# A change to a kernel

A Trainium2 kernel in raw Bass for eight cores. Each change is traced through the code before it is run; then its result is given, and at the end why.

## The inputs

From the reference program:

~~~python
kernel_name = 'mk_adj_ffn_d2_adj_r2_12b235'
~~~

The reference program's inputs, by name, type and shape, before any split over the cores:

~~~text
x: float32 [2048, 128]
adj: int32 [2048, 2048]
L0_gnn_Wq: float32 [128, 128]
L0_gnn_bq: float32 [128]
L0_gnn_Wk: float32 [128, 128]
L0_gnn_bk: float32 [128]
L0_gnn_Wv: float32 [128, 128]
L0_gnn_bv: float32 [128]
L0_ffn_router_w: float32 [8, 128]
L0_ffn_w1: float32 [8, 128, 128]
L0_ffn_b1: float32 [8, 128]
L0_ffn_w2: float32 [8, 128, 128]
L0_ffn_b2: float32 [8, 128]
L1_gnn_W: float32 [128, 128]
L1_gnn_a: float32 [256, 1]
L1_ffn_Wg: float32 [128, 8]
L1_ffn_bg: float32 [8]
L1_ffn_bias: float32 [8]
L1_ffn_W1: float32 [8, 128, 256]
L1_ffn_b1: float32 [8, 256]
L1_ffn_W2: float32 [8, 256, 128]
L1_ffn_b2: float32 [8, 128]
~~~

## The kernel

This version passes the check below. Parts that the changes do not touch are left out, as marked.

~~~python
import numpy as np
import concourse.bass as bass
from concourse import mybir
from contextlib import ExitStack
P = 128
N = 2048
D = 128
TILES = N // P
GROUP = 4
GROUPS = TILES // GROUP
PAIR = 2
GW = GROUP * P
CHUNKS = N // GW
EXPERTS = 8
WSCALE = 64.0
MASKED = -9.0e15
# ... lines 17 to 25 stand in the diff
    ctx = ExitStack()
    with ctx:
        def sb(name, shape, dt=f32):
            return ctx.enter_context(nc.sbuf_tensor(name, shape, dt))
        def sem(name):
            return ctx.enter_context(nc.semaphore(name))
# ... lines 32 to 42 left out
        pT = sb("pT", [P, 2, TILES, PAIR * P])
# ... lines 44 to 48 left out
        oT = sb("oT", [P, GW])
# ... lines 50 to 53 left out
        ident = sb("ident", [P, P])
# ... lines 55 to 64 left out
        w2a = sb("w2a", [P, EXPERTS, D])
        w1b_raw = sb("w1b_raw", [P, EXPERTS * 2 * D])
        w1b = sb("w1b", [P, 2, EXPERTS * 2 * D], f16)
        w2b = sb("w2b", [P, EXPERTS * 2 * D])
        bq = sb("bq", [P, 1])
        bqs = sb("bqs", [P, 1])
        bk = sb("bk", [P, 1])
# ... lines 72 to 78 stand in the diff
        acol = sb("acol", [P, 2])
        wT = raw[:, 12 * D:13 * D]
        w_acol = sb("w_acol", [P, 2])
        w_arep = sb("w_arep", [P, P])
        wa_col = sb("wa_col", [P, 2, 1], f16)
# ... lines 84 to 92 left out
        gates = sb("gates", [P, TILES, EXPERTS])
        gate_slot = sb("gate_slot", [P, GROUP, EXPERTS])
        gt = {n: sb(f"gt_{n}", [P, GROUP, EXPERTS])
              for n in ("logit", "w1", "first", "rest", "w2", "second")}
        gm = {n: sb(f"gm_{n}", [P, GROUP]) for n in ("max", "at1", "max2", "at2", "sum", "e2", "gate1", "gate2")}
        cT = sb("cT", [EXPERTS, GW])
# ... lines 99 to 105 stand in the diff
        rest_loaded = sem("rest_loaded")
        late_w_loaded = sem("late_w_loaded")
        w1b_hi, w1b_lo = sem("w1b_hi"), sem("w1b_lo")
        split_hi = sem("split_hi")
        split_lo = sem("split_lo")
        bias_made = sem("bias_made")
# ... lines 112 to 115 left out
        def held(eng, *waits):
            for s, n in waits:
                need(eng, s, n)
        class NormChain:
            def __init__(self, name):
                self.stats = sb(f"{name}_stats", [P, GROUP, 6])
# ... lines 122 to 132 stand in the diff
                self.lo_done = sem(f"{name}_lo_done")
        SPLIT3 = ((0, 0), (1, 0), (0, 1))
        pre = NormChain("pre")
        post = NormChain("post")
        att_neg = post.xn
        def norm_stats(dve, ch, i, g, *ready, tiles=GROUP):
            held(dve, (ch.aggregated, GROUP * i), *ready)
            for u in range(tiles):
                dve.bn_stats(ch.stats[:, u, :], x[:, GROUP * g + u, :]).then_inc(ch.stats_done, 1)
            held(dve, (ch.stats_done, GROUP * i + tiles),
                 (ch.centred, GROUP * i), (ch.var_done, i))
            for u in range(tiles):
                dve.bn_aggr(ch.mv[:, u, :], ch.stats[:, u, :]).then_inc(ch.aggregated, 1)
        def norm_rstd(gp, ch, i, tiles=GROUP):
            held(gp, (ch.aggregated, GROUP * i + tiles), (ch.rstd_done, i))
            gp.tensor_scalar(ch.var[:, 0:tiles], ch.mv[:, 0:tiles, 1], EPS, None, ALU.add).then_inc(ch.var_done, 1)
            held(gp, (ch.var_done, i + 1), (ch.centred, GROUP * i))
            gp.tensor_tensor(ch.rstd[:, 0:tiles], ch.var[:, 0:tiles], minus_half[:, 0:tiles], ALU.pow).then_inc(ch.rstd_done, 1)
        def norm_centre_dve(dve, ch, i, g, tiles=GROUP):
            held(dve, (ch.rstd_done, i + 1), (ch.turned, i))
# ... lines 153 to 158 stand in the diff
                mm = pe.transpose(bank[b][:, u * P:(u + 1) * P], ch.xn[:, u, :], ident[:, :])
            mm.then_inc(ch.turned, 1)
        def norm_hi(act, ch, i, g, b, tiles=GROUP):
            held(act, (ch.turned, i + 1))
            act.activation(xT[:, g, 0, 0:tiles * P], bank[b][:, 0:tiles * P], ACT.Copy).then_inc(ch.hi_done, 1)
        def norm_lo(dve, ch, i, g, b, tiles=GROUP):
            held(dve, (ch.hi_done, i + 1))
            cols = slice(0, tiles * P)
            dve.tensor_tensor(xT[:, g, 1, cols], bank[b][:, cols], xT[:, g, 0, cols], ALU.subtract)\
               .then_inc(ch.lo_done, 1)
# ... lines 169 to 171 left out
        q_ready, k_ready, v_ready = sem("q_ready"), sem("k_ready"), sem("v_ready")
        q_float, k_float = sem("q_float"), sem("k_float")
        q_hi, k_hi = sem("q_hi"), sem("k_hi")
        q_lo, k_lo, v_done = sem("q_lo"), sem("k_lo"), sem("v_done")
        v_hi, v_lo = sem("v_hi"), sem("v_lo")
        QSCALE = float(D) ** -0.5
        QKV_BANKS = ((0, 1, 2), (3, 6, 7))
        def tiles_in(g):
            return range(GROUP * g, GROUP * g + GROUP)
        def first_stats_dve(dve, g):
            dve.wait_ge(x_loaded[g], 16)
            for n in tiles_in(g):
                dve.bn_stats(first["stats"][:, n, :], x[:, n, :]).then_inc(post.stats_done, 1)
# ... lines 185 to 187 left out
        def first_rstd_gp(gp, g):
            mine = slice(GROUP * g, GROUP * (g + 1))
# ... lines 190 to 193 left out
            gp.tensor_tensor(first["rstd"][:, mine], first["var"][:, mine], minus_half[:, :], ALU.pow)\
# ... lines 195 to 200 left out
                dve.tensor_scalar(first_xn[g % 2][:, n % GROUP, :], x[:, n, :], first["mv"][:, n, 0:1],
                                  first["rstd"][:, n:n + 1], ALU.subtract, ALU.mult).then_inc(post.centred, 1)
        def first_turn_pe(pe, g):
# ... lines 204 to 206 left out
            for u in range(GROUP):
                mm = pe.transpose(bank[4 + g % 2][:, u * P:(u + 1) * P], first_xn[g % 2][:, u, :], ident[:, :])
# ... lines 209 to 339 left out
        def spill(eng, who, A, g, u, quarters=range(QUARTERS)):
            n, pair = GROUP * g + u, 2 * g + u // 2
            for q in quarters:
                src = bank[4 + q % 2][:, :].rearrange("p (j i) -> p j i", i=P)
                keys, rows = slice(4 * q, 4 * q + 4), slice((u % 2) * P, (u % 2 + 1) * P)
# ... lines 345 to 358 left out
        def values_pe(pe, A, pair, w, part, parts):
# ... lines 360 to 362 left out
            for j in range(part * step, part * step + step):
                for n, (s, t) in enumerate(SPLIT3):
                    mm = pe.matmul(bank[6 + w][:, 0:PAIR * P], v16[:, j, s, :], pT16[:, w, j, t, :],
# ... lines 366 to 372 left out
        def turn_back_pe(pe, A, pair, w):
            held(pe, (A.s["out_copied"], pair + 1))
            for t in range(PAIR):
                mm = pe.transpose(bank[6 + w][:, t * P:(t + 1) * P],
                                  oT[:, (PAIR * w + t) * P:(PAIR * w + t + 1) * P], ident[:, :])
            mm.then_inc(A.s["out_turned"], 1)
        def pair_x(pair):
            return x[:, bass.ts(pair, PAIR), :]
        def elu_act(act, A, pair, w):
            held(act, (A.s["out_turned"], pair + 1), (A.s["inverted"], PAIR * (pair + 1)), (A.s["x_done"], pair - 1))
            for t in range(PAIR):
                turned, share = bank[6 + w][:, t * P:(t + 1) * P], rinv_of(PAIR * pair + t)
                act.activation(att[:, PAIR * w + t, :], turned, ACT.Relu, scale=share)
                act.activation(att_neg[:, PAIR * w + t, :], turned, ACT.Exp, scale=share).then_inc(A.s["normed"], 1)
        def elu_dve(dve, A, pair, w):
            held(dve, (A.s["normed"], PAIR * (pair + 1)))
            mine = slice(PAIR * w, PAIR * w + PAIR)
            dve.scalar_tensor_tensor(pair_x(pair), att_neg[:, mine, :], 1.0, pair_x(pair), ALU.min, ALU.add)\
               .then_inc(A.s["added"], 1)
            held(dve, (A.s["added"], pair + 1))
            dve.scalar_tensor_tensor(pair_x(pair), att[:, mine, :], -1.0, pair_x(pair), ALU.add, ALU.add)\
               .then_inc(A.s["x_done"], 1)
# ... lines 395 to 400 stand in the diff
            gw = (g0, g1)[layer]
            for u in range(tiles):
                for n, (s, t) in enumerate(SPLIT3):
                    mm = pe.matmul(bank[b][:, u * EXPERTS:(u + 1) * EXPERTS],
                                   xT[:, g, s, u * P:(u + 1) * P], gw[:, t, :], start=n == 0, stop=n == 2)
            mm.then_inc(logits_ready, 1)
        def wide(t, tiles):
            return t[:, 0:tiles].unsqueeze(2).broadcast_to([P, tiles, EXPERTS])
        def gate_dve(dve, layer, i, g, b, k, tiles=GROUP):
# ... lines 410 to 412 left out
            def after(steps, *others):
                held(dve, (gate_step, GATE_STEPS * i + steps), *others)
# ... lines 415 to 461 left out
            elif k == 14:
                after(13)
                ins = dve.tensor_tensor(M["gate2"], M["e2"], M["gate1"], ALU.mult)
            elif k == 15:
                after(13)
                ins = dve.tensor_tensor(T["first"], T["first"], wide(gm["gate1"], tiles), ALU.mult)
            elif k == 16:
# ... lines 469 to 510 stand in the diff
            held(pe, (pre.lo_done, i + 1), (fired, m + 1 - HIDDEN_BANKS))
            for n, (s, t) in enumerate(SPLIT3):
                mm = pe.matmul(bank[b][:, :], w1a[:, s, e, :], xT[:, g, t, :], start=n == 0, stop=n == 2)
            mm.then_inc(hidden, 1)
        def fire_act(act, g, e):
            m = EXPERTS * g + e
# ... lines 517 to 566 stand in the diff
        def w_a_dve(dve):
            dve.wait_ge(w_a_ready, 1)
            dve.tensor_copy(w_acol[:, :], bank[6][:, 0:2]).then_inc(w_a_copied, 1)
            dve.wait_ge(w_a_copied, 1)
            dve.tensor_scalar(w_arep[:, :], ident[:, :], 0.0, w_acol[:, 1:2], ALU.mult, ALU.add).then_inc(w_a_rep, 1)
        def b_pe(pe, g):
            held(pe, (post.lo_done, GROUPS + g + 1))
            for n, (s, t) in enumerate(SPLIT3):
                mm = pe.matmul(bank[6][:, :], wa_rep[:, s, :], xT[:, g, t, :], start=n == 0, stop=n == 2)
            mm.then_inc(b_ready, 1)
# ... lines 577 to 582 left out
        def wh_pe(pe, g):
            held(pe, (a_done, 1), (b_done, 2 * (g + 1)))
            for u in range(GROUP):
                for n, (s, t) in enumerate(SPLIT3):
                    mm = pe.matmul(bank[6][:, u * P:(u + 1) * P], xT[:, g, s, u * P:(u + 1) * P],
                                   wa[:, t, :], start=n == 0, stop=n == 2)
            mm.then_inc(wh_ready, 1)
# ... lines 590 to 593 left out
        def a_pe(pe):
            held(pe, (b_done, 2))
            for u in range(OWN):
                for n, (s, t) in enumerate(SPLIT3):
                    mm = pe.matmul(bank[6][:, u:u + 1], xT[:, 0, s, u * P:(u + 1) * P], wa_col[:, t, :],
# ... lines 599 to 621 left out
        FIRST_BANK, PRE_BANK, POST_BANK = 3, 7, 6
# ... lines 623 to 625 left out
        def attention_pe(pe):
# ... lines 627 to 634 left out
            for g in range(GROUPS):
                last = g == GROUPS - 1
# ... lines 637 to 657 left out
            values_pe(pe, A, pairs - 1, 1, 1, 4)
            hidden_pe(pe, 0, 0, 2)
# ... lines 660 to 673 stand in the diff
                last = g == GROUPS - 1
                for u in range(GROUP):
                    pair, w, there = before(g, u, 2)
                    if not (last and u + 1 >= GROUP):
# ... lines 678 to 684 left out
                    if last and u == GROUP - 1:
                        norm_lo(dve, pre, i, 0, FIRST_BANK)
                    spill(dve, "dve", A, g, u, (2, 3))
# ... lines 688 to 704 stand in the diff
            split_act(act, early_splits[LOADED:])
            for g in range(GROUPS):
                last = g == GROUPS - 1
                for u in range(GROUP):
# ... lines 709 to 719 left out
                    if last and u == 0:
                        act.wait_ge(late_w_loaded, 32)
                        act.activation(w1b[:, 0, :], w1b_raw[:, :], ACT.Copy, scale=WSCALE).then_inc(w1b_hi, 1)
            pairs = TILES // PAIR
            out_act(act, A, pairs - 2, 0)
            for e in range(3):
# ... lines 726 to 739 stand in the diff
        def post_at(g):
            return POST_AT_LAST if g == LAST else POST_AT
        def experts_pe(pe, g):
            for e in range(EXPERTS + 1):
                if g < LAST and e == PRE_AT["turn"]:
# ... lines 745 to 762 stand in the diff
            if e == when["turn"]:
                post_turn_pe(pe, j)
            if e == when["b"]:
# ... lines 766 to 768 left out
            if e == when["wh"]:
                wh_pe(pe, j)
        def experts_act(act, g):
# ... lines 772 to 781 stand in the diff
                if g > 0:
                    post_act(act, g - 1, e, post_at(g))
                if e + AHEAD < EXPERTS and not begun(g, e + AHEAD):
# ... lines 785 to 791 stand in the diff
                norm_hi(act, post, GROUPS + j, j, POST_BANK)
            if e == when["b"]:
                b_act(act, j)
            if j == 0 and e == when["a"]:
                a_act(act)
# ... lines 797 to 824 stand in the diff
                    dve.scalar_tensor_tensor(w1b[:, 1, half], w1b_raw[:, half], WSCALE, w1b[:, 0, half],
                                             ALU.mult, ALU.subtract).then_inc(w1b_lo, 1)
                if g == 0 and e == LATE_ELU_AT + 1:
# ... lines 828 to 833 left out
        own = {k: sem(f"own_{k}") for k in (
# ... lines 835 to 837 left out
        OWN_W = OWN * P
        OWN_OUT_BANKS = 3
        OWN_BIAS_BANK = 6
        I1 = GROUPS
        FRONT, BACK = range(CHUNKS - 1), range(CHUNKS - 1, CHUNKS)
        OWN_STEPS = [(u, q) for part in (FRONT, BACK) for u in range(OWN) for q in part]
        TURN_BANKS = (0, 1, 5)
        OUT_BANKS = ((2, 3), (4, 7))
# ... lines 846 to 923 left out
        def own_values_pe(pe, part, u):
            chunks = (FRONT, BACK)[part]
            held(pe, (wh_done, chunks.stop))
            for q in chunks:
                held(pe, own_spilled(OWN_STEPS.index((u, q))))
                for t in tiles_in(q):
                    mm = pe.matmul(bank[OUT_BANKS[part][u]][:, 0:D], pT[:, 0, t, u * P:(u + 1) * P], v[:, t, :],
# ... lines 931 to 952 left out
        def own_hidden_pe(pe, e):
            b = e % 3
            held(pe, (pre.lo_done, I1 + 1), (own["fired"], 2 * (e - 2)))
            for k in range(2):
                for n, (s, t) in enumerate(SPLIT3):
                    mm = pe.matmul(bank[b][:, k * OWN_W:(k + 1) * OWN_W], w1b[:, s, (2 * e + k) * P:(2 * e + k + 1) * P],
                                   xT[:, 0, t, 0:OWN_W], start=n == 0, stop=n == 2)
                mm.then_inc(own["hidden"], 1)
        def own_fire_act(act, e):
            for k in range(2):
                m = 2 * e + k
                held(act, (own["hidden"], 2 * (e + 1)))
                act.activation(own_hid[m], bank[e % 3][:, k * OWN_W:(k + 1) * OWN_W], ACT.Relu,
                               bias=b1b[:, m:m + 1], scale=1.0 / WSCALE).then_inc(own["fired"], 1)
        def own_mix_pe(pe, e):
            b = 3 + e % OWN_OUT_BANKS
            held(pe, (own["fired"], 2 * (e + 1)), (own["weighed_in"], OWN * (e + 1 - OWN_OUT_BANKS)))
            for u in range(OWN):
                for k in range(2):
                    m = 2 * e + k
                    mm = pe.matmul(bank[b][:, u * P:(u + 1) * P], own_hid[m][:, u * P:(u + 1) * P],
                                   w2b[:, m * D:(m + 1) * D], start=k == 0, stop=k == 1)
# ... lines 975 to 981 stand in the diff
                   .then_inc(own["weighed_in"], 1)
        block = ctx.enter_context(nc.Block())
        @block.sync
        def _(sp):
            for t in range(GROUPS):
                sp.dma_start(x[:, GROUP * t:GROUP * t + GROUP, :],
                             a["x"][GW * t:GW * (t + 1), :].rearrange("(u p) d -> p u d", p=P)).then_inc(x_loaded[t], 16)
            A = at[0]
            adj_load(sp, A, 0, 0)
            adj_load(sp, A, 0, 1)
# ... lines 992 to 1000 stand in the diff
                adj_load(sp, A, n // GROUP, n % GROUP)
            sp.dma_start(w1b_raw[:, :], a["w1b"]).then_inc(late_w_loaded, 16)
            sp.dma_start(w2b[:, :], a["w2b"]).then_inc(late_w_loaded, 16)
            sp.wait_ge(own["weighed_in"], OWN * EXPERTS)
            stored = sem("stored")
            sp.dma_start(out.rearrange("(u p) d -> p u d", p=P), x[:, 0:OWN, :]).then_inc(stored, 16)
            sp.wait_ge(stored, 16)
        @block.gpsimd
        def _(gp):
            gp.memset(minus_half[:, :], -0.5).then_inc(consts_made, 1)
            gp.memset(ident[:, :], 0.0).then_inc(consts_made, 1)
            for e in range(EXPERTS):
# ... lines 1013 to 1020 stand in the diff
            q_lo_gp(gp, 0)
            for g in range(1, GROUPS):
# ... lines 1023 to 1027 left out
            for g in range(GROUPS):
                v_lo_gp(gp, g)
# ... lines 1030 to 1052 stand in the diff
        def _(act):
            for dst, name in ((w_raw, "wqkv"), (bq[:, :], "bq"), (bk[:, :], "bk")):
                act.dma_start(dst, a[name]).then_inc(qkv_w_loaded, 16)
# ... lines 1056 to 1064 left out
            for g in range(GROUPS):
                v_hi_act(act, g)
# ... lines 1067 to 1072 stand in the diff
            own_spill(act, "act", 2)
            b_act(act, LAST)
# ... lines 1075 to 1083 left out
                own_elu_act(act, u)
            norm_hi(act, pre, I1, 0, PRE_BANK, tiles=OWN)
# ... lines 1086 to 1092 stand in the diff
            first_turn_pe(pe, 0)
            first_turn_pe(pe, 1)
# ... lines 1095 to 1097 left out
                if g + 2 < GROUPS:
                    first_turn_pe(pe, g + 2)
# ... lines 1100 to 1105 stand in the diff
            own_turn_pe(pe, 2)
            b_pe(pe, LAST)
# ... lines 1108 to 1116 left out
            norm_turn(pe, pre, I1, PRE_BANK, (own["normed"], OWN), tiles=OWN)
            gates_pe(pe, 1, I1, 0, PRE_BANK, tiles=OWN)
            pe.wait_ge(w1b_lo, 2)
            for e in range(3):
# ... lines 1121 to 1129 stand in the diff
        @block.vector
        def _(dve):
# ... lines 1132 to 1137 left out
            dve.tensor_scalar(bqs[:, :], bq[:, :], QSCALE, None, ALU.mult).then_inc(bias_made, 1)
# ... lines 1139 to 1148 left out
                    mask_dve(dve, at[0], 0, g)
                v_dve(dve, g)
# ... lines 1151 to 1159 stand in the diff
            own_scores_dve(dve, LAST)
            own_max_dve(dve, 1)
# ... lines 1162 to 1171 left out
            norm_stats(dve, pre, I1, 0, (own["x_done"], OWN), tiles=OWN)
            norm_centre_dve(dve, pre, I1, 0, tiles=OWN)
            norm_lo(dve, pre, I1, 0, PRE_BANK, tiles=OWN)
            for k in range(GATE_STEPS + 1):
# ... lines 1176 to 1183 stand in the diff
    from concourse import mybir
    import concourse.bacc as bacc
# ... lines 1186 to 1210 left out
    n, rows = i["x"].shape[0], i["x"].shape[0] // CORES
# ... lines 1212 to 1225 left out
~~~

## The check

Each version is built for the chip and then run in the instruction-level simulator with its race detector on. The run must end, and the outputs must be finite and agree with the reference within bounds. A version can fail by a data race, a semaphore race, a deadlock, NaN or inf, wrong values, a read of memory that it has not written, or a refusal by the build. The simulator fills memory that was never written with NaN and refuses most reads of bytes that still belong to an earlier tile. The race detector takes semaphore waits and drains, with what follows from them, as order. Queue order serves between TensorE's matmuls and transposes, except in the row-tile case below; on another engine it does not order a compute instruction's write after an earlier compute instruction's read, whatever the distance. It also counts as data races, when nothing orders them, two engines on one PSUM bank and 32-partition quadrant, reads included; two matmuls from different row tiles of one tiling mode into one bank and quadrant; and two Pool instructions in which different Q7 cores both read or both write the same 16 partitions, the cores being counted from each operand's start partition. A wait on an engine's compute instruction covers its earlier compute instructions. Most reads of SBUF or PSUM bytes last written under another tensor's name are refused, padding included.

## Change 1, to the kernel above

~~~diff
--- before.py
+++ after.py
@@ -17,9 +17,11 @@
 SLOPE = 0.2
 EPS = 1e-5
 H_RING = 8
+QUAD = 32
+TERMS = 3
+TALL = QUAD * TERMS
 OWN = 2
 CORES = TILES // OWN
-Y_RING = 4
 def two_layer_graph_moe(nc, a, out):
     f32, f16, bf16, i32 = mybir.dt.float32, mybir.dt.float16, mybir.dt.bfloat16, mybir.dt.int32
     ALU, ACT, AX = mybir.AluOpType, mybir.ActivationFunctionType, mybir.AxisListType
@@ -72,7 +74,14 @@
         bvb = sb("bvb", [P, D])
         b1a = sb("b1a", [P, EXPERTS])
         b1b = sb("b1b", [P, 2 * EXPERTS])
-        b2a = sb("b2a", [EXPERTS, D])
+        b2a = sb("b2a", [TALL, D])
+        b2_split = sb("b2_split", [TALL, 2, D], f16)
+        ident16 = sb("ident16", [P, P], f16)
+        pick_row = sb("pick_row", [TALL, EXPERTS])
+        pick = sb("pick", [TALL, EXPERTS, P], f16)
+        gate_terms = sb("gate_terms", [P, GROUP, TALL], f16)
+        gate_rest = sb("gate_rest", [P, GROUP, EXPERTS])
+        gate_rows = sb("gate_rows", [TALL, 2, GW], f16)
         b2b = sb("b2b", [EXPERTS, D])
         gbias = sb("gbias", [P, EXPERTS])
         gbias2 = sb("gbias2", [P, EXPERTS])
@@ -99,7 +108,7 @@
         bank = [ctx.enter_context(nc.psum_tensor(f"bank{i}", [P, GW], f32)) for i in range(8)]
         def tiles_of(b):
             return bank[b][:, :].rearrange("p (u d) -> p u d", d=D)
-        consts_made = sem("consts_made")
+        consts_made, terms_made = sem("consts_made"), sem("terms_made")
         x_loaded = [sem(f"x_loaded{g}") for g in range(GROUPS)]
         qkv_w_loaded = sem("qkv_w_loaded")
         w1a_loaded = sem("w1a_loaded")
@@ -122,11 +131,13 @@
                 self.mv = sb(f"{name}_mv", [P, GROUP, 2])
                 self.var = sb(f"{name}_var", [P, GROUP])
                 self.rstd = sb(f"{name}_rstd", [P, GROUP])
+                self.neg = sb(f"{name}_neg", [P, GROUP])
                 self.xn = sb(f"{name}_xn", [P, GROUP, D])
                 self.stats_done = sem(f"{name}_stats_done")
                 self.aggregated = sem(f"{name}_aggregated")
                 self.var_done = sem(f"{name}_var_done")
                 self.rstd_done = sem(f"{name}_rstd_done")
+                self.negated = sem(f"{name}_negated")
                 self.centred = sem(f"{name}_centred")
                 self.turned = sem(f"{name}_turned")
                 self.hi_done = sem(f"{name}_hi_done")
@@ -153,6 +164,14 @@
             for u in range(tiles):
                 dve.tensor_scalar(ch.xn[:, u, :], x[:, GROUP * g + u, :], ch.mv[:, u, 0:1],
                                   ch.rstd[:, u:u + 1], ALU.subtract, ALU.mult).then_inc(ch.centred, 1)
+        def norm_centre_gp(gp, ch, i, j, g):
+            held(gp, (ch.rstd_done, i + 1), (ch.negated, j + 1), (ch.turned, i), (skip_added, g if ch is pre else 0))
+            for u in range(GROUP):
+                gp.tensor_scalar(ch.xn[:, u, :], x[:, GROUP * g + u, :], ch.neg[:, u:u + 1],
+                                 ch.rstd[:, u:u + 1], ALU.add, ALU.mult).then_inc(ch.centred, 1)
+        def norm_neg_gp(gp, ch, i, j):
+            held(gp, (ch.aggregated, GROUP * (i + 1)), (ch.centred, GROUP * i))
+            gp.tensor_scalar(ch.neg[:, :], ch.mv[:, :, 0], -1.0, None, ALU.mult).then_inc(ch.negated, 1)
         def norm_turn(pe, ch, i, b, *bank_free, tiles=GROUP):
             held(pe, (ch.centred, GROUP * i + tiles), *bank_free)
             for u in range(tiles):
@@ -395,6 +414,9 @@
         logits_ready, gate_step, gate_exp = sem("logits_ready"), sem("gate_step"), sem("gate_exp")
         ct_ready, ct_copied, b2_ready, b2_added = sem("ct_ready"), sem("ct_copied"), sem("b2_ready"), sem("b2_added")
         gates_kept, skip_added = sem("gates_kept"), sem("skip_added")
+        gate_cut, terms_turned, rows_copied = sem("gate_cut"), sem("terms_turned"), sem("rows_copied")
+        spread, out_added, b2_hi, b2_lo = sem("spread"), sem("out_added"), sem("b2_hi"), sem("b2_lo")
+        TERMS_STEPS = 4
         GATE_STEPS = 18
         def gates_pe(pe, layer, i, g, b, tiles=GROUP):
             held(pe, (pre.lo_done, i + 1))
@@ -469,42 +491,71 @@
                 after(15)
                 ins = dve.tensor_tensor(T["second"], T["second"], wide(gm["gate2"], tiles), ALU.mult)
             elif k == 17:
-                after(17, (ct_ready, i))
+                after(17, (gate_cut, TERMS_STEPS * min(i, GROUPS)))
                 ins = dve.tensor_tensor(gate_slot[:, 0:tiles, :], T["first"], T["second"], ALU.add)
             else:
-                after(18, (gates_kept, i))
+                after(18)
                 dve.tensor_copy(gates[:, GROUP * g:GROUP * g + tiles, :], gate_slot[:, 0:tiles, :]).then_inc(gates_kept, 1)
                 return
             ins.then_inc(gate_step, 1)
         def gate_exp_gp(gp, i, tiles=GROUP):
             held(gp, (gate_step, GATE_STEPS * i + 8))
             gp.tensor_tensor(gm["e2"][:, 0:tiles], euler[:, 0:tiles], gm["max2"][:, 0:tiles], ALU.pow).then_inc(gate_exp, 1)
-        def bias2_turn_pe(pe, i, b, tiles=GROUP):
-            held(pe, (gate_step, GATE_STEPS * (i + 1)), (b2_added, i))
+        def gate_term(k):
+            return gate_terms[:, :, QUAD * k:QUAD * k + EXPERTS]
+        def gate_cut_dve(dve, i):
+            held(dve, (gate_step, GATE_STEPS * (i + 1)), (terms_turned, i), (terms_made, 1))
+            dve.tensor_copy(gate_term(0), gate_slot[:, :, :]).then_inc(gate_cut, 1)
+            held(dve, (gate_cut, TERMS_STEPS * i + 1))
+            dve.tensor_tensor(gate_rest[:, :, :], gate_slot[:, :, :], gate_term(0), ALU.subtract).then_inc(gate_cut, 1)
+            held(dve, (gate_cut, TERMS_STEPS * i + 2))
+            dve.tensor_copy(gate_term(1), gate_rest[:, :, :]).then_inc(gate_cut, 1)
+            held(dve, (gate_cut, TERMS_STEPS * i + 3))
+            dve.tensor_tensor(gate_term(2), gate_rest[:, :, :], gate_term(1), ALU.subtract).then_inc(gate_cut, 1)
+        def terms_bank(b):
+            return bank[b][0:TALL, 0:GW // 2].bitcast(f16)
+        def terms_turn_pe(pe, i, b):
+            held(pe, (gate_cut, TERMS_STEPS * (i + 1)), (terms_made, 6))
+            for u in range(GROUP):
+                mm = pe.transpose(terms_bank(b)[:, u * P:(u + 1) * P], gate_terms[:, u, :], ident16[:, :])
+            mm.then_inc(terms_turned, 1)
+        def rows_act(act, i, b):
+            held(act, (terms_turned, i + 1), (spread, EXPERTS * (i - 1)), (mixed_in, EXPERTS * (i - 2) + 1))
+            act.activation(gate_rows[:, i % 2, :], terms_bank(b), ACT.Copy).then_inc(rows_copied, 1)
+        def b2_split_act(act):
+            held(act, (rest_loaded, 160))
+            act.activation(b2_split[:, 0, :], b2a[:, :], ACT.Copy).then_inc(b2_hi, 1)
+        def b2_split_dve(dve):
+            held(dve, (b2_hi, 1))
+            dve.tensor_tensor(b2_split[:, 1, :], b2a[:, :], b2_split[:, 0, :], ALU.subtract).then_inc(b2_lo, 1)
+        def bias2_turn_pe(pe, b, tiles):
+            held(pe, (gate_step, GATE_STEPS * (GROUPS + 1)))
             for u in range(tiles):
                 mm = pe.transpose(bank[b][0:EXPERTS, u * P:(u + 1) * P], gate_slot[:, u, :], ident[:, :])
             mm.then_inc(ct_ready, 1)
-        def bias2_act(act, i, b, tiles=GROUP):
-            held(act, (ct_ready, i + 1), (b2_ready, i))
+        def bias2_act(act, b, tiles):
+            held(act, (ct_ready, 1))
             act.activation(cT[:, 0:tiles * P], bank[b][0:EXPERTS, 0:tiles * P], ACT.Copy).then_inc(ct_copied, 1)
-        def bias2_pe(pe, layer, i, b, tiles=GROUP):
-            held(pe, (ct_copied, i + 1))
+        def bias2_pe(pe, b, tiles):
+            held(pe, (ct_copied, 1))
             for u in range(tiles):
-                mm = pe.matmul(bank[b][:, u * P:(u + 1) * P], cT[:, u * P:(u + 1) * P],
-                               (b2a, b2b)[layer][:, :], start=True, stop=True)
+                mm = pe.matmul(bank[b][:, u * P:(u + 1) * P], cT[:, u * P:(u + 1) * P], b2b[:, :],
+                               start=True, stop=True)
             mm.then_inc(b2_ready, 1)
         def skip_gp(gp, i, g):
             held(gp, (pre.centred, GROUP * (i + 1)))
             gp.tensor_tensor(x[:, bass.ts(g, GROUP), :], x[:, bass.ts(g, GROUP), :], pre.xn[:, :, :], ALU.add)\
                .then_inc(skip_added, 1)
-        def bias2_dve(dve, i, g, b, *x_ready, tiles=GROUP):
-            held(dve, (b2_ready, i + 1), *x_ready, (skip_added, min(i, GROUPS - 1) + 1))
-            mine = x[:, GROUP * g:GROUP * g + tiles, :]
+        def bias2_dve(dve, b, tiles, *x_ready):
+            held(dve, (b2_ready, 1), *x_ready)
+            mine = x[:, 0:tiles, :]
             dve.tensor_tensor(mine, mine, tiles_of(b)[:, 0:tiles, :], ALU.add)\
                .then_inc(b2_added, 1)
         hid = [hid_ring[:, r, :] for r in range(H_RING)]
-        hidden, fired, mixed_in, added = sem("hidden"), sem("fired"), sem("mixed_in"), sem("added")
-        HIDDEN_BANKS, OUTPUT_BANKS = 2, 3
+        hidden, fired, mixed_in = sem("hidden"), sem("fired"), sem("mixed_in")
+        weighed, moe_copied, moe_turned = sem("weighed"), sem("moe_copied"), sem("moe_turned")
+        HIDDEN_BANKS = 2
+        SPREAD_BANKS, OUT_OF_GROUP = (2, 4), (5, 3, 5, 3)
         def hidden_pe(pe, i, g, e):
             m = EXPERTS * g + e
             b = e % HIDDEN_BANKS
@@ -517,50 +568,43 @@
             held(act, (hidden, m + 1), (mixed_in, m + 1 - H_RING))
             act.activation(hid[e % H_RING], bank[e % HIDDEN_BANKS][:, :], ACT.Gelu, bias=b1a[:, e:e + 1],
                            scale=1.0 / WSCALE).then_inc(fired, 1)
-        def output_bank(e):
-            return HIDDEN_BANKS + e % OUTPUT_BANKS
-        def bank_before(e):
-            if e >= OUTPUT_BANKS:
-                return e - OUTPUT_BANKS
-            return max(o for o in range(EXPERTS) if output_bank(o) == output_bank(e)) - EXPERTS
+        def spread_pe(pe, g, e):
+            m = EXPERTS * g + e
+            held(pe, (rows_copied, g + 1), (weighed, m - 1))
+            pe.matmul(bank[SPREAD_BANKS[e % 2]][:, :], pick[:, e, :], gate_rows[:, g % 2, :], start=True, stop=True)\
+              .then_inc(spread, 1)
+        def weigh_dve(dve, g, e):
+            m = EXPERTS * g + e
+            held(dve, (fired, m + 1), (spread, m + 1))
+            dve.tensor_tensor(hid[e % H_RING], hid[e % H_RING], bank[SPREAD_BANKS[e % 2]][:, :], ALU.mult)\
+               .then_inc(weighed, 1)
         def mix_pe(pe, g, e):
-            b, m, before_m = output_bank(e), EXPERTS * g + e, EXPERTS * g + bank_before(e)
-            held(pe, (fired, m + 1),
-                 (weighed, before_m + 1),
-                 (b2_added, 1 if g == 0 and b == FIRST_BANK else 0))
+            m, out_bank = EXPERTS * g + e, bank[OUT_OF_GROUP[g]]
+            if e == 0:
+                held(pe, (rows_copied, g + 1), (b2_lo, 1), (out_added, g - 1))
+                for k in range(2):
+                    pe.matmul(out_bank[:, :], b2_split[:, k, :], gate_rows[:, g % 2, :], start=k == 0, stop=False)
+            held(pe, (weighed, m + 1))
+            pe.matmul(out_bank[:, :], w2a[:, e, :], hid[e % H_RING], start=False, stop=e == EXPERTS - 1)\
+              .then_inc(mixed_in, 1)
+        def moe_copy_act(act, g):
+            held(act, (mixed_in, EXPERTS * (g + 1)), (moe_turned, g))
+            act.activation(oT[:, :], bank[OUT_OF_GROUP[g]][:, :], ACT.Copy).then_inc(moe_copied, 1)
+        def moe_turn_pe(pe, g):
+            held(pe, (moe_copied, g + 1))
             for u in range(GROUP):
-                mine = slice(u * P, (u + 1) * P)
-                mm = pe.matmul(bank[b][:, mine], hid[e % H_RING][:, mine], w2a[:, e, :], start=True, stop=True)
-            mm.then_inc(mixed_in, 1)
-        weighed = sem("weighed")
-        weighed_y = [pT[:, 1, 2 * r:2 * r + 2, :].rearrange("p t (h d) -> p (t h) d", d=D) for r in range(Y_RING)]
-        bias_y = pT[:, 1, 2 * Y_RING:2 * Y_RING + 2, :].rearrange("p t (h d) -> p (t h) d", d=D)
-        bias_copied = sem("bias_copied")
-        def weigh_dve(dve, g, e):
-            held(dve, (mixed_in, EXPERTS * g + e + 1), (gates_kept, g + 1),
-                 (added, GROUP * (EXPERTS * g + e + 1 - Y_RING)))
-            dve.tensor_tensor(weighed_y[e % Y_RING], tiles_of(output_bank(e)),
-                              gates[:, bass.ts(g, GROUP), e:e + 1].broadcast_to([P, GROUP, D]), ALU.mult)\
-               .then_inc(weighed, 1)
-        def add_gp(gp, g, e):
-            held(gp, (weighed, EXPERTS * g + e + 1), (added, GROUP * (EXPERTS * g + e)),
-                 (b2_added, g + 1 if (g == 0) or e >= BIAS_AT + 3 else g),
-                 (skip_added, g + 1))
+                mm = pe.transpose(bank[OUT_OF_GROUP[g]][:, u * P:(u + 1) * P], oT[:, u * P:(u + 1) * P], ident[:, :])
+            mm.then_inc(moe_turned, 1)
+        def out_dve(dve, g):
+            held(dve, (moe_turned, g + 1), (skip_added, g + 1))
             mine = x[:, bass.ts(g, GROUP), :]
-            gp.tensor_tensor(mine, mine, weighed_y[e % Y_RING], ALU.add).then_inc(added, GROUP)
-        def bias2_copy_act(act, g, b):
-            held(act, (b2_ready, g + 1), (b2_added, g))
-            act.activation(bias_y, tiles_of(b), ACT.Copy).then_inc(bias_copied, 1)
-        def bias2_gp(gp, g, e):
-            held(gp, (bias_copied, g), (added, GROUP * (EXPERTS * g + e)))
-            mine = x[:, bass.ts(g, GROUP), :]
-            gp.tensor_tensor(mine, mine, bias_y, ALU.add).then_inc(b2_added, 1)
+            dve.tensor_tensor(mine, mine, tiles_of(OUT_OF_GROUP[g]), ALU.add).then_inc(out_added, 1)
         wh_ready, wh_done = sem("wh_ready"), sem("wh_done")
         b_ready, b_done, a_ready, a_done = sem("b_ready"), sem("b_done"), sem("a_ready"), sem("a_done")
         w_a_ready, w_a_copied, w_a_rep = sem("w_a_ready"), sem("w_a_copied"), sem("w_a_rep")
         def w_a_pe(pe):
             pe.wait_ge(w1a_loaded, 80)
-            pe.wait_ge(rest_loaded, 128)
+            pe.wait_ge(rest_loaded, 160)
             pe.wait_ge(q_float, GROUPS)
             pe.wait_ge(k_float, GROUPS)
             pe.matmul(bank[6][:, 0:2], wT, acol[:, :], start=True, stop=True).then_inc(w_a_ready, 1)
@@ -660,14 +704,14 @@
             values_pe(pe, A, pairs - 1, 1, 2, 4)
             values_pe(pe, A, pairs - 1, 1, 3, 4)
             hidden_pe(pe, 0, 0, 3)
-            bias2_turn_pe(pe, i, FIRST_BANK)
+            terms_turn_pe(pe, i, FIRST_BANK)
             turn_back_pe(pe, A, pairs - 1, 1)
-            bias2_pe(pe, 0, i, FIRST_BANK)
+            spread_pe(pe, 0, 0)
         def attention_dve(dve):
             A, i = at[0], 0
             masked_max0(dve, A, 0, 0)
             w_a_dve(dve)
-            dve.wait_ge(rest_loaded, 128)
+            dve.wait_ge(rest_loaded, 160)
             dve.tensor_tensor(gbias[:, :], gbias[:, :], gbias2[:, :], ALU.add).then_inc(bias_made, 1)
             dve.wait_ge(bias_made, 2)
             for g in range(GROUPS):
@@ -688,17 +732,17 @@
                     if g == 0 and u == 0:
                         split_dve(dve, early_splits[1:LOADED], 1)
                     if g == 0 and u == 1:
+                        b2_split_dve(dve)
                         split_dve(dve, early_splits[LOADED:], LOADED)
                     if last and u == 1:
                         norm_stats(dve, pre, i, 0, (A.s["x_done"], PAIR))
-                    if last and u == 2:
-                        norm_centre_dve(dve, pre, i, 0)
-            for k in range(GATE_STEPS + 1):
+            for k in range(GATE_STEPS):
                 gate_dve(dve, 0, i, 0, FIRST_BANK, k)
-            bias2_dve(dve, i, 0, FIRST_BANK)
+            gate_cut_dve(dve, 0)
         def attention_act(act):
             A, i = at[0], 0
             exp_act(act, A, 0, 0)
+            b2_split_act(act)
             act.wait_ge(w1a_loaded, 80)
             split_act(act, early_splits[1:LOADED])
             act.wait_ge(w_a_rep, 1)
@@ -726,14 +770,13 @@
                 fire_act(act, 0, e)
             out_act(act, A, pairs - 1, 1)
             fire_act(act, 0, 3)
-            bias2_act(act, i, FIRST_BANK)
-        BIAS_AT = 2
-        BIAS_BANK = 5
+            rows_act(act, i, FIRST_BANK)
         AHEAD = 2
         LAST = GROUPS - 1
-        PRE_AT = {"stats": 0, "rstd": 1, "centre": 2, "skip": 3, "turn": 4, "hi": 4, "lo": 4, "gates": 6}
-        POST_AT = {"stats": 1, "rstd": 2, "centre": 3, "turn": 5, "hi": 5, "lo": 5, "b": 7, "a": 8, "wh": 8}
-        POST_AT_LAST = {"stats": 1, "rstd": 2, "centre": 3, "turn": 5, "hi": 5, "lo": 5, "b": 7, "wh": 8}
+        PRE_AT = {"stats": 0, "turn": 2, "hi": 2, "lo": 2, "gates": 3, "rows": 7}
+        OUT_AT = 0
+        POST_AT = {"stats": 1, "turn": 4, "hi": 4, "lo": 4, "b": 6, "a": 7, "wh": 7}
+        POST_AT_LAST = {"stats": 1, "turn": 4, "hi": 4, "lo": 4, "b": 6, "wh": 7}
         SCORES_AT_LAST = {4: 0, 6: 1, 8: 2}
         def begun(g, e):
             return g == 0 and e < 4
@@ -745,18 +788,22 @@
                     norm_turn(pe, pre, g + 1, PRE_BANK, (at[0].s["normed"], TILES))
                 if g < LAST and e == PRE_AT["gates"]:
                     gates_pe(pe, 0, g + 1, g + 1, PRE_BANK)
-                if g > 0 and e == BIAS_AT:
-                    bias2_turn_pe(pe, g, BIAS_BANK)
-                if g > 0 and e == BIAS_AT + 1:
-                    bias2_pe(pe, 0, g, BIAS_BANK)
+                if g < LAST and e == PRE_AT["rows"]:
+                    terms_turn_pe(pe, g + 1, PRE_BANK)
                 if g > 0:
                     post_pe(pe, g - 1, e, post_at(g))
                 if e + AHEAD < EXPERTS and not begun(g, e + AHEAD):
                     hidden_pe(pe, g, g, e + AHEAD)
                 elif g < LAST and EXPERTS <= e + AHEAD < EXPERTS + AHEAD:
                     hidden_pe(pe, g + 1, g + 1, e + AHEAD - EXPERTS)
+                if e + 1 < EXPERTS:
+                    spread_pe(pe, g, e + 1)
+                elif e + 1 == EXPERTS and g < LAST:
+                    spread_pe(pe, g + 1, 0)
                 if e < EXPERTS:
                     mix_pe(pe, g, e)
+                if e == OUT_AT and g > 0:
+                    moe_turn_pe(pe, g - 1)
         def post_turn_pe(pe, j):
             norm_turn(pe, post, GROUPS + j, POST_BANK, (at[0].s["normed"], TILES), (wh_done, j))
         def post_pe(pe, j, e, when):
@@ -772,10 +819,10 @@
             for e in range(EXPERTS + 1):
                 if g < LAST and e == PRE_AT["hi"]:
                     norm_hi(act, pre, g + 1, g + 1, PRE_BANK)
-                if g > 0 and e == BIAS_AT:
-                    bias2_act(act, g, BIAS_BANK)
-                if g > 0 and e == BIAS_AT + 2:
-                    bias2_copy_act(act, g, BIAS_BANK)
+                if g < LAST and e == PRE_AT["rows"]:
+                    rows_act(act, g + 1, PRE_BANK)
+                if g > 0 and e == OUT_AT:
+                    moe_copy_act(act, g - 1)
                 if g == 0 and e == LATE_ELU_AT:
                     for pair in LATE_PAIRS:
                         elu_act(act, at[0], pair, pair % 2)
@@ -785,7 +832,7 @@
                     fire_act(act, g, e + AHEAD)
                 elif g < LAST and EXPERTS <= e + AHEAD < EXPERTS + AHEAD:
                     fire_act(act, g + 1, e + AHEAD - EXPERTS)
-        LATE_ELU_AT = 3
+        LATE_ELU_AT = 1
         LATE_PAIRS = (TILES // PAIR - 2, TILES // PAIR - 1)
         def post_act(act, j, e, when):
             if e == when["hi"]:
@@ -797,28 +844,28 @@
             if e == when["wh"]:
                 wh_act(act, j)
         def post_stats_dve(dve, j):
-            norm_stats(dve, post, GROUPS + j, j, (added, GROUP * EXPERTS * (j + 1)))
+            norm_stats(dve, post, GROUPS + j, j, (out_added, j + 1))
         def post_dve(dve, j, e, when):
             if e == when["stats"]:
                 post_stats_dve(dve, j)
-            if e == when["centre"]:
-                norm_centre_dve(dve, post, GROUPS + j, j)
             if e == when["lo"]:
                 norm_lo(dve, post, GROUPS + j, j, POST_BANK)
         def experts_dve(dve, g):
-            steps_at = {6: range(0, 7), 7: range(7, 14), 8: range(14, GATE_STEPS + 1)}
+            steps_at = {3: range(0, 6), 4: range(6, 12), 5: range(12, GATE_STEPS)}
             for e in range(EXPERTS + 1):
                 if e < EXPERTS:
                     weigh_dve(dve, g, e)
+                if g > 0 and e == OUT_AT + 1:
+                    out_dve(dve, g - 1)
                 if g < LAST:
                     if e == PRE_AT["stats"]:
                         norm_stats(dve, pre, g + 1, g + 1, (at[0].s["x_done"], PAIR * (g + 2)))
-                    if e == PRE_AT["centre"]:
-                        norm_centre_dve(dve, pre, g + 1, g + 1)
                     if e == PRE_AT["lo"]:
                         norm_lo(dve, pre, g + 1, g + 1, PRE_BANK)
                     for k in steps_at.get(e, ()):
                         gate_dve(dve, 0, g + 1, g + 1, PRE_BANK, k)
+                    if e == 6:
+                        gate_cut_dve(dve, g + 1)
                 if g == 0 and e in (1, 3):
                     half = slice((e // 2) * EXPERTS * D, (e // 2 + 1) * EXPERTS * D)
                     dve.wait_ge(w1b_hi, 1)
@@ -975,7 +1022,7 @@
             mm.then_inc(own["mixed_in"], 1)
         def own_add_dve(dve, e):
             held(dve, (own["mixed_in"], e + 1), (own["weighed_in"], OWN * e),
-                 *(((gates_kept, I1 + 1),) if e == 0 else ()))
+                 *(((gates_kept, 1),) if e == 0 else ()))
             for u in range(OWN):
                 dve.scalar_tensor_tensor(x[:, u, :], bank[3 + e % OWN_OUT_BANKS][:, u * P:(u + 1) * P],
                                          gates[:, u, e:e + 1], x[:, u, :], ALU.mult, ALU.add)\
@@ -992,9 +1039,12 @@
             for dst, name in ((g_raw[:, 0, :], "router"), (g_raw[:, 1, :], "wg"), (wa_raw, "wa"), (wT, "wT"),
                               (w1a_raw, "w1a")):
                 sp.dma_start(dst, a[name]).then_inc(w1a_loaded, 16)
-            for dst, name in ((w2a[:, :, :], "w2a"), (b1a[:, :], "b1a"), (b1b[:, :], "b1b"), (b2a[:, :], "b2a"),
+            for dst, name in ((w2a[:, :, :], "w2a"), (b1a[:, :], "b1a"), (b1b[:, :], "b1b"),
                               (b2b[:, :], "b2b"), (acol[:, :], "acol")):
                 sp.dma_start(dst, a[name]).then_inc(rest_loaded, 16)
+            sp.wait_ge(terms_made, 2)
+            for k in range(TERMS):
+                sp.dma_start(b2a[QUAD * k:QUAD * k + EXPERTS, :], a["b2a"]).then_inc(rest_loaded, 16)
             for dst, name in ((gbias[:, :], "bg"), (gbias2[:, :], "gate_bias")):
                 sp.dma_start(dst, a[name].partition_broadcast(P)).then_inc(rest_loaded, 16)
             for n in range(2, TILES):
@@ -1013,8 +1063,20 @@
                 gp.memset(order[:, :, e], float(EXPERTS - e)).then_inc(consts_made, 1)
             gp.memset(euler[:, :], float(np.float32(np.e))).then_inc(consts_made, 1)
             gp.wait_ge(consts_made, 3 + EXPERTS)
+            gp.memset(gate_terms[:, :, :], 0.0).then_inc(terms_made, 1)
+            gp.memset(b2a[:, :], 0.0).then_inc(terms_made, 1)
             gp.affine_select(out=ident[:, :], in_=ident[:, :], compare_op=ALU.not_equal, fill=1.0, base=0,
                              pattern=[[-1, P]], channel_multiplier=1).then_inc(consts_made, 1)
+            gp.wait_ge(consts_made, 4 + EXPERTS)
+            gp.tensor_copy(ident16[:, :], ident[:, :]).then_inc(terms_made, 1)
+            gp.tensor_tensor(pick_row[:, :], ident[0:TALL, 0:EXPERTS], ident[0:TALL, QUAD:QUAD + EXPERTS], ALU.add)\
+              .then_inc(terms_made, 1)
+            gp.wait_ge(terms_made, 4)
+            gp.tensor_tensor(pick_row[:, :], pick_row[:, :], ident[0:TALL, 2 * QUAD:2 * QUAD + EXPERTS], ALU.add)\
+              .then_inc(terms_made, 1)
+            gp.wait_ge(terms_made, 5)
+            gp.tensor_copy(pick[:, :, :], pick_row[:, :].unsqueeze(2).broadcast_to([TALL, EXPERTS, P]))\
+              .then_inc(terms_made, 1)
             for g in range(GROUPS):
                 first_rstd_gp(gp, g)
             k_lo_gp(gp, 0)
@@ -1030,23 +1092,26 @@
             mask_gp(gp, A, 0, 3)
             for n in range(GROUP, TILES):
                 mask_gp(gp, A, n // GROUP, n % GROUP)
+            norm_neg_gp(gp, pre, 0, 0)
             norm_rstd(gp, pre, 0)
+            norm_centre_gp(gp, pre, 0, 0, 0)
             skip_gp(gp, 0, 0)
             gate_exp_gp(gp, 0)
             for g in range(GROUPS):
-                for e in range(EXPERTS):
-                    if g < LAST and e == PRE_AT["rstd"]:
-                        norm_rstd(gp, pre, g + 1)
-                    if g > 0 and e == post_at(g)["rstd"]:
-                        norm_rstd(gp, post, GROUPS + g - 1)
-                    if g < LAST and e == PRE_AT["skip"]:
-                        skip_gp(gp, g + 1, g + 1)
-                    if g > 0 and e == BIAS_AT + 3:
-                        bias2_gp(gp, g, e)
-                    if g < LAST and e == 7:
-                        gate_exp_gp(gp, g + 1)
-                    add_gp(gp, g, e)
+                if g < LAST:
+                    norm_neg_gp(gp, pre, g + 1, g + 1)
+                    norm_rstd(gp, pre, g + 1)
+                    norm_centre_gp(gp, pre, g + 1, g + 1, g + 1)
+                    skip_gp(gp, g + 1, g + 1)
+                if g > 0:
+                    norm_neg_gp(gp, post, GROUPS + g - 1, g - 1)
+                    norm_rstd(gp, post, GROUPS + g - 1)
+                    norm_centre_gp(gp, post, GROUPS + g - 1, g - 1, g - 1)
+                if g < LAST:
+                    gate_exp_gp(gp, g + 1)
+            norm_neg_gp(gp, post, GROUPS + LAST, LAST)
             norm_rstd(gp, post, 2 * GROUPS - 1)
+            norm_centre_gp(gp, post, GROUPS + LAST, LAST, LAST)
             norm_rstd(gp, pre, I1, tiles=OWN)
             gate_exp_gp(gp, I1, tiles=OWN)
         @block.scalar
@@ -1067,6 +1132,7 @@
             attention_act(act)
             for g in range(GROUPS):
                 experts_act(act, g)
+            moe_copy_act(act, LAST)
             for u in range(OWN):
                 own_exp_act(act, 0, u)
             norm_hi(act, post, GROUPS + LAST, LAST, POST_BANK)
@@ -1086,7 +1152,7 @@
             for e in range(EXPERTS):
                 own_fire_act(act, e)
                 if e == 2:
-                    bias2_act(act, I1, OWN_BIAS_BANK, tiles=OWN)
+                    bias2_act(act, OWN_BIAS_BANK, OWN)
         @block.tensor
         def _(pe):
             pe.wait_ge(consts_made, 4 + EXPERTS)
@@ -1100,6 +1166,7 @@
             attention_pe(pe)
             for g in range(GROUPS):
                 experts_pe(pe, g)
+            moe_turn_pe(pe, LAST)
             for c in range(2):
                 own_turn_pe(pe, c)
             post_turn_pe(pe, LAST)
@@ -1121,9 +1188,9 @@
                 own_hidden_pe(pe, e)
             for e in range(EXPERTS):
                 if e == 1:
-                    bias2_turn_pe(pe, I1, OWN_BIAS_BANK, tiles=OWN)
+                    bias2_turn_pe(pe, OWN_BIAS_BANK, OWN)
                 if e == 3:
-                    bias2_pe(pe, 1, I1, OWN_BIAS_BANK, tiles=OWN)
+                    bias2_pe(pe, OWN_BIAS_BANK, OWN)
                 own_mix_pe(pe, e)
                 if e + 3 < EXPERTS:
                     own_hidden_pe(pe, e + 3)
@@ -1151,9 +1218,9 @@
             attention_dve(dve)
             for g in range(GROUPS):
                 experts_dve(dve, g)
+            out_dve(dve, LAST)
+            post_stats_dve(dve, LAST)
             own_max_dve(dve, 0)
-            post_stats_dve(dve, LAST)
-            norm_centre_dve(dve, post, GROUPS + LAST, LAST)
             own_spill(dve, "dve", 0)
             norm_lo(dve, post, GROUPS + LAST, LAST, POST_BANK)
             own_spill(dve, "dve", 1)
@@ -1176,8 +1243,8 @@
                 gate_dve(dve, 1, I1, 0, PRE_BANK, k, tiles=OWN)
             for e in range(EXPERTS):
                 if e == 4:
-                    bias2_dve(dve, I1, 0, OWN_BIAS_BANK, (own["weighed_in"], OWN * e), tiles=OWN)
-                    dve.wait_ge(b2_added, I1 + 1)
+                    bias2_dve(dve, OWN_BIAS_BANK, OWN, (own["weighed_in"], OWN * e))
+                    dve.wait_ge(b2_added, 1)
                 own_add_dve(dve, e)
 def kernel(**inputs):
     import numpy as np
~~~

### Trace

1. Hunks in order.
 - Constants TALL=96, QUAD=32; Y_RING goes.
 - New SBUF: b2a at 96 rows, b2_split, ident16, pick_row, pick, gate_terms, gate_rest, gate_rows, `neg` per chain. New semaphores: terms_made, negated, gate_cut, terms_turned, rows_copied, spread, out_added, b2_hi/lo, moe_copied, moe_turned.
 - Centring moves from Vector to Pool (norm_neg_gp, norm_centre_gp).
 - Gate step 17 waits on gate_cut; step 18 runs for layer 1 only.
 - Layer 0 mixing: spread (banks 2, 4), in-place weighing of hid, accumulation in banks 5, 3, 5, 3, copy to oT, transpose back, one add into x.
 - The `weighed_y` ring and `bias_y` in pT and their Pool adds go; the bias2 helpers become layer 1 only.
 - rest_loaded 128 becomes 160; stage positions, LATE_ELU_AT and queue tails change.

2. Constants. terms_made rises on Pool alone: gate_terms memset 1, b2a memset 2, ident16 3, pick_row 4 and 5, pick 6. Waits sit before each dependent step: consts_made 12 before ident16, 4 before the second pick_row, 5 before pick. All operands start at partition 0, so Q7 cores stay on their own partitions. pick_row[32k+e, e]=1; each ident slice has its single 1 per column at rows e, 32+e, 64+e. Every byte of pick is written.

3. b2a. Who writes the padding rows? The memset writes all 96 under that name, and `sp.wait_ge(terms_made, 2)` precedes the three DMAs to rows 0, 32, 64. rest_loaded counts 5+3+2=10 DMAs, 160, so both waits and b2_split_act ask for the full total. The two memsets come early on Pool, so SP cannot stall on a cycle.

4. Gate terms. For i=0: copy to f16 (gate_cut 1), remainder 2, second term 3, third 4. Steps for i=1 wait on 5, 6, 7. Could gate_rest be overwritten under step 4 of the previous round? Step 2 waits for 4i+1, which includes count 4i. gate_terms columns are protected by `(terms_turned, i)`, gate_slot by `TERMS_STEPS * min(i, GROUPS)`, which is 16 for I1=4. Unused columns are zero from the memset, covered by `(terms_made, 1)`.

5. f16 transpose. gate_terms[:, u, :] is [128,96], the output [96,128] f16 in a view of 256 fp32 = 512 f16 columns, 1024 bytes of one bank. The Trainium skill's PSUM page says 2-byte transposes write word pairs; 128 unit-step elements starting on a 4-byte boundary land correctly. They clear the bank's bits, but later groups there begin with start. ScalarE may read f16 from PSUM.

6. gate_rows slot i%2. rows_act waits `spread >= 8(i-1)` and `mixed_in >= 8(i-2)+1`. For i=2 that is spread 8 and mixed_in 1: all group 0 spreads and its bias matmuls (earlier on TensorE than the first counted mix) are finished. i=3: 16 and 9. Holds.

7. Spread banks. m=0: bank 2 was an attention bank. Is its last reader ordered? rows_copied 1 follows all earlier ACT work and, via terms_turned and gate_cut, all earlier Vector work. The same covers bank 4 for m=1 and bank 5 for the first mix. m=9: weighed 8, so m=7's reader of bank 4 is complete. m=31 waits 30, reader m=29 counted.

8. Output banks. Group 0 in 5, group 1 in 3: bank 3's earlier readers precede rows_copied 1. Group 2 in 5 waits out_added 1, group 3 in 3 waits out_added 2. moe_turn overwrites the bank after moe_copied. Accumulation: only the first bias matmul has start, it covers all 512 columns and 128 output partitions, and no other group is open there. K=96 and K=128 both start at row 0.

9. Arithmetic. spread gives gate_e(token) on every partition; hid*gate, then w2a[:, e, :] as stationary gives [D, token]; bias is b2 hi plus lo against three gate terms; transposing restores [token, D]. The algebra equals the old sum; the third f16 term may be subnormal, an error near 2^-25.

10. oT. moe_copy_act(0) waits mixed_in 8; TensorE's earlier turn_back reads finish before that, and those waited for the old ACT writes. Later rounds wait `moe_turned, g`.

11. Pool centring. neg waits aggregated 4(i+1) and centred 4i; centre waits negated, rstd_done, turned i, and for pre skip_added g, which closes the overwrite of pre.xn under skip_gp. mv is rewritten only after centred 4i, which follows neg. For post, i=4+j but negated j+1, so the index offset agrees. post.xn is also att_neg: does the late elu still read it? It runs on Vector in g=0, e=2; post aggregation for j=0 is later on Vector, and Pool waits on it.
 pre I1 is centred by Vector after rstd_done 5, and Pool issued that after skip 3.

12. x. out_dve waits skip_added g+1; post bn_stats waits out_added j+1; post centre on Pool follows aggregated. skip waits centred 4(i+1), so Pool's reads precede its write.

13. Stall test, loop g=1. Vector e=0: weigh(1,0), already spread at the end of loop 0; pre stats. TensorE e=0: spread(1,1), mix(1,0), moe_turn(0), with ACT's moe_copy issued before fire(1,2) and needing mixed_in 8. Vector e=1: weigh, out_dve(0), post stats. Pool: pre centre, skip, post centre, gate_exp(2). TensorE e=2 turn, Vector lo; e=3 logits; Vector k=6..11 at e=4 needs gate_exp, whose Pool predecessors need only Vector e≤1 and earlier turns. e=6 gate_cut, e=7 terms_turn, rows_act, spread(2,0). No wait points forward.
 Is bank 7 free for the next norm_turn at e=2? spread(g+1,0) already made TensorE wait for rows_copied.

14. g=0 late elu: ACT e=1 sets normed 16 before TensorE's e=2 turn into bank 7; Vector adds at e=2 or after, needing only normed. No cycle. Loop end: ACT moe_copy(3), TensorE moe_turn(3), Vector out_dve(3), before the own work; own values in bank 3 wait on Vector spills that follow out_dve.

15. Left out: the own-score banks and the full SBUF list. Growth is about 5.8 KiB per partition and the total cannot be formed. gates_kept is now raised once, matching `(gates_kept, 1)`; ct_ready, ct_copied, b2_ready, b2_added likewise count to 1.

16. No printed line yields a fault. The riskiest new access is the reuse of attention banks 2, 4 and 5 by spread and mix; `(rows_copied, g + 1)` closes it. Residual risk lies in the unseen own-score lines and in space. The forecast is a pass.

Verdict before the run: it passes the check (chance of passing: 79 in 100).

### Result

The version passed the check. It also gave the right result on a Trainium2 chip.

## Why change 1 passed

A near version deadlocked:

~~~text
DeadlockException: Deadlock detected!
simulate(): machine quiescent with 17 timeline(s) still parked — deadlock:
  Core 0: ACT waits for PE, PE waits for ACT.
  Core 0: ACT is stuck at I-735 (Activation, kernel.py:182): pre_turned (Sem121) is 1 and must be >= 2. PE I-2206 (Matmult, kernel.py:178) would add 1, but comes 3 instructions after I-2203, where PE is stuck; 3 more instructions would add to it.
  Core 0: PE is stuck at I-2203 (Matmult, kernel.py:178): att0_normed (Sem161) is 12 and must be >= 16. ACT I-742 (Activation, kernel.py:405) would add 1, bu
~~~

From that version to this one (the hunks that bear on the fault; 8 others are left out):

~~~diff
--- before.py
+++ after.py
@@ -825,5 +833,5 @@
                 elif g < LAST and EXPERTS <= e + AHEAD < EXPERTS + AHEAD:
                     fire_act(act, g + 1, e + AHEAD - EXPERTS)
-        LATE_ELU_AT = 3
+        LATE_ELU_AT = 1
         LATE_PAIRS = (TILES // PAIR - 2, TILES // PAIR - 1)
         def post_act(act, j, e, when):
~~~

The tightest place is the order of two ACT steps in group 0. `PRE_AT` puts `norm_hi` for the next group at e=2; it waits for `pre_turned` 2. TensorE's `norm_turn` at e=2 waits for `(at[0].s["normed"], TILES)`, which is 16. Only `elu_act` raises that count, once per tile, and the two late pairs (6 and 7) supply the last 4 of 16. With `LATE_ELU_AT = 1`, ACT issues them at e=1, ahead of `norm_hi`, and the wait is met.

The near version has `LATE_ELU_AT = 3`. Its `PRE_AT` line is not printed, but its message shows `norm_hi` ahead of the late `elu_act` on ACT: `att0_normed` is 12 and must be 16, and the ACT increment that would help (I-742) stands behind I-735, where ACT is parked on `pre_turned` 1, needing 2. PE is parked at I-2203, the transpose whose group adds that count at I-2206. Each engine waits for something later on the other's queue.

The rule comes from the code and the message: an engine does not reach an instruction behind a wait that is unmet. The late pairs need nothing later: their `out_turned` comes from `attention_pe`, and `x_done` reaches 6 from pairs 0 to 5; their third wait, on `inverted`, is fed by lines left out, and the pass covers it. The 8 other hunks of that diff are not printed; the message names only instructions of `norm_turn`, `norm_hi` and `elu_act`. The passing version ran correctly on a chip; for the near version only the simulator's message is shown.

The trace in hindsight. The forecast was right. Step 14 decided it: "ACT e=1 sets normed 16 before TensorE's e=2 turn" is exactly the order whose absence hung the near version. Step 16 names another place, the reuse of banks 2, 4 and 5, as the riskiest.

Step 15 is false in "about 5.8 KiB": the new tensors add 512+256+32+2048+768+128+2048+32 = 5824 bytes per partition, 5.69 KiB. The recounts of 160, 16, 8 and 30 agree with the code.

Step 15 rested on left-out lines for the own-score banks and the space total; step 7 took the banks' earlier readers partly from such lines. The pass settles space for the build and those bank orders for the simulator's check.

To carry over. When pipeline stages are moved earlier on one engine, compare each moved wait with the position of the instructions that feed it on every queue in the chain, here `PRE_AT["hi"]` and `PRE_AT["turn"]` against `LATE_ELU_AT`.
